# A change to a kernel

A Trainium2 kernel in Tile for eight cores. Each change is traced through the code before it is run; then its result is given, and at the end why.

## The inputs

From the reference program:

~~~python
kernel_name = 'mk_adj_resnorm_d2_adj_r2_5b0937'
~~~

The reference program's inputs, by name, type and shape, before any split over the cores:

~~~text
x: bfloat16 [16, 512, 128]
adj: bfloat16 [512, 512]
L0_gnn_W1: bfloat16 [256, 128]
L0_gnn_b1: bfloat16 [256]
L0_gnn_g1: bfloat16 [256]
L0_gnn_be1: bfloat16 [256]
L0_gnn_W2: bfloat16 [128, 256]
L0_gnn_b2: bfloat16 [128]
L0_gnn_g2: bfloat16 [128]
L0_gnn_be2: bfloat16 [128]
L1_gnn_alpha_train: bfloat16 [512]
L1_gnn_w: bfloat16 [128, 128]
L1_gnn_d: bfloat16 [128]
L1_gnn_fc_in_w: bfloat16 [128, 128]
L1_gnn_fc_in_b: bfloat16 [128]
~~~

## The kernel

This version passes the check below.

~~~python
import concourse.bass as bass
import concourse.tile as tile
from concourse import mybir
from concourse.kernels.custom_comms.operand import DstId, get_peer_info, remote_transfer
from concourse.libnrt import ArmIdentity
from math import comb
BF = mybir.dt.bfloat16
F32 = mybir.dt.float32
ALU = mybir.AluOpType
ACT = mybir.ActivationFunctionType
AX = mybir.AxisListType
EPS = 1e-5
DT = 0.125
SH = 0.125
GROUPS = [list(range(8))]
BY_LOGICAL = {ArmIdentity(k, n=128).logical: ArmIdentity(k, n=128).pa for k in range(128)}
def input_shard_spec():
    return {"x": (("core_a", "core_b", "hbm"), None, None)}
def kernel(tc, ins, outs):
    nc = tc.nc
    out = outs[0]
    V, S, P, T = nc.vector, nc.scalar, nc.gpsimd, nc.tensor
    with tc.sbuf_pool(name="c", bufs=1) as sb, tc.psum_pool(name="pm", bufs=8) as pm:
        def st(shape, dt, name):
            return sb.tile(shape, dt, name=name)
        def bank(nm, dt=F32):
            return pm.tile([128, 512 if dt == F32 else 1024], dt, name=nm, tag="bank")
        wn = st([128, 128], BF, "wn")
        vec = st([8, 128], BF, "vec")
        al = st([128, 4], BF, "al")
        A = st([128, 4, 512], BF, "A")
        X = st([128, 2, 512], BF, "X")
        w1n = st([128, 2, 128], BF, "w1n")
        w2n = st([128, 256], BF, "w2n")
        fcw = st([128, 128], BF, "fcw")
        ident = st([128, 128], BF, "ident")
        ident2 = st([128, 128], BF, "ident2")
        dI = st([128, 128], BF, "dI")
        ones = st([128, 128], BF, "ones")
        mones = st([128, 1], BF, "mones")
        Cb = st([128, 128], BF, "Cb")
        ex1 = st([128, 2, 3], F32, "ex1")
        ex2 = st([128, 3], F32, "ex2")
        ev1 = st([128, 8, 6], F32, "ev1")
        ev2 = st([128, 8, 3], F32, "ev2")
        GX2 = st([128, 8, 4, 64], BF, "GX2")
        GX3 = st([128, 8, 4, 64], BF, "GX3")
        G3 = st([128, 4, 512], BF, "G3")
        GM = st([128, 8, 9, 16], BF, "GM")
        every = [st([128, 8, 512], BF, f"every{b}") for b in range(2)]
        pid = nc.tensor.partition_id()
        pidp = nc.gpsimd.partition_id()
        PQ = st([128, 272], BF, "PQ")
        coefs = sorted({comb(k, j) for k in range(8) for j in range(k + 1)})
        sid = {c: st([128, 128], BF, f"sid{c}") for c in coefs + [9]}
        fcs = {c: st([128, 128], BF, f"fcs{c}") for c in sorted({comb(8, j) for j in range(9)})}
        with tc.collective(replica_groups=GROUPS, shared_outs=[ev1[:], ev2[:], GX2[:], GX3[:], GM[:], every[0][:], every[1][:]], sems=11) as cc, \
                tc.manual_schedule():
            S.preload_act_table_set("natural_log_exp_and_others")
            adj = ins["adj"].rearrange("(p k) m -> p k m", k=4)
            nc.sync.dma_start(A[:, 0:2, :], adj[:, 0:2, :])
            nc.scalar.dma_start(A[:, 2:4, :], adj[:, 2:4, :])
            nc.sync.dma_start(X[:], ins["x"].rearrange("b (p k) d -> p b (k d)", k=4))
            nc.sync.dma_start(w1n[:], ins["L0_gnn_W1"].rearrange("(c p) d -> p c d", c=2))
            nc.sync.dma_start(al[:], ins["L1_gnn_alpha_train"].rearrange("(p k) -> p k", k=4))
            nc.sync.dma_start(wn[:], ins["L1_gnn_w"][:, :])
            nc.sync.dma_start(vec[4:5, :], ins["L1_gnn_d"][:].unsqueeze(0))
            nc.sync.dma_start(vec[0:2, :], ins["L0_gnn_g1"].rearrange("(c p) -> c p", c=2))
            nc.sync.dma_start(vec[2:4, :], ins["L0_gnn_be1"].rearrange("(c p) -> c p", c=2))
            nc.sync.dma_start(vec[5:6, :], ins["L1_gnn_fc_in_b"][:].unsqueeze(0))
            nc.sync.dma_start(vec[6:7, :], ins["L0_gnn_g2"][:].unsqueeze(0))
            nc.sync.dma_start(vec[7:8, :], ins["L0_gnn_be2"][:].unsqueeze(0))
            V.memset(ones[:], 1.0)
            V.memset(mones[:], -1.0)
            V.memset(ex1[:], 1.0)
            V.memset(ex2[:], 1.0)
            eps = st([128, 1], F32, "eps")
            V.memset(eps[:], EPS)
            shb = st([128, 1], F32, "shb")
            V.memset(shb[:], SH)
            P.affine_select(out=ident[:], in_=ones[:], compare_op=ALU.is_equal, fill=0.0, base=0,
                            pattern=[[-1, 128]], channel_multiplier=1)
            nc.gpsimd.dma_start(fcw[:], ins["L1_gnn_fc_in_w"][:, :])
            nc.gpsimd.dma_start(w2n[:], ins["L0_gnn_W2"][:, :])
            pid16 = pidp * 16
            wide = ones[:].unsqueeze(1).to_broadcast([128, 4, 128])
            def warm(n, nm, half=False):
                wb = bank(nm)
                for _ in range(n):
                    T.matmul(wb[:], lhsT=ones[:], rhs=wide, start=True, stop=True)
                if half:
                    T.matmul(wb[:, 0:256], lhsT=ones[:], rhs=wide[:, 0:2, :], start=True, stop=True)
            warm(5, "w0", True)
            A4 = A[:].rearrange("p k (q j) -> p k j q", j=4)
            rs = st([128, 4], F32, "rs")
            junkA = st([128, 512], BF, "junkA")
            Ad = st([128, 4, 128], BF, "Ad")
            dps = bank("dps")
            ats = [bank(f"at{j}", BF) for j in range(4)]
            V.tensor_scalar(Cb[:], ident[:], 1.0 / 128, None, ALU.subtract)
            P.tensor_copy(PQ[:, 0:16], Cb[:, bass.ds(pid16, 16)])
            V.tensor_scalar(dI[:], ident[:], -1.0, None, ALU.mult)
            V.tensor_scalar(ident2[:], ident[:], 2.0, None, ALU.mult)
            sl = list(sid)
            for c in sl[:10]:
                V.tensor_scalar(sid[c][:], Cb[:], DT * c, None, ALU.mult)
            for k in range(4):
                P.affine_select(out=Ad[:, k, :], in_=A4[:, k, k, :], compare_op=ALU.is_equal, fill=0.0, base=0,
                                pattern=[[-1, 128]], channel_multiplier=1)
                if k % 2 == 0:
                    S.activation(junkA[:], A[:, k, :], ACT.Copy, accum_out=rs[:, k:k + 1])
                else:
                    V.tensor_reduce(rs[:, k:k + 1], A[:, k, :], AX.X, ALU.add)
            first = [True]
            def colsum(k):
                for j in range(4):
                    T.matmul(dps[:, j:j + 1], lhsT=A4[:, k, j, :], rhs=ones[:, 0:1], start=first[0], stop=False,
                             skip_group_check=True)
                    first[0] = False
            def tposeA(j, k):
                T.transpose(ats[j][:, k * 128:(k + 1) * 128], A4[:, k, j, :], ident[:])
            for k in range(2):
                colsum(k)
                for j in range(4):
                    tposeA(j, k)
            for k in range(2, 4):
                colsum(k)
            for j in range(4):
                T.matmul(dps[:, j:j + 1], lhsT=Ad[:, j, :], rhs=mones[:], start=False, stop=True, skip_group_check=True)
            for j in range(4):
                for k in range(2, 4):
                    tposeA(j, k)
            deg = st([128, 4], F32, "deg")
            dinv = st([128, 4], F32, "dinv")
            V.scalar_tensor_tensor(deg[:], dps[:, 0:4], 1.0, rs[:, 0:4], ALU.add, ALU.add)
            S.activation(deg[:], deg[:], ACT.Ln)
            ab = st([128, 4], F32, "ab")
            S.activation(dinv[:], deg[:], ACT.Exp, scale=-0.5)
            AT = st([128, 4, 512], BF, "AT")
            Xs = st([128, 2, 4, 128], BF, "Xs")
            Xv = X[:].rearrange("p b (k d) -> p b k d", k=4)
            dR = st([128, 4, 128], BF, "dR")
            def xs(E, b, k):
                E.tensor_scalar(Xs[:, b, k, :], Xv[:, b, k, :], dinv[:, k:k + 1], None, ALU.mult)
            def unself(k):
                P.tensor_tensor(A4[:, k, k, :], A4[:, k, k, :], ident[:], ALU.subtract)
            V.tensor_copy(AT[:, 0, :], ats[0][:, 0:512])
            for k in range(2):
                unself(k)
            for k in range(2):
                S.activation(dR[:, k, :], ident[:], ACT.Copy, scale=dinv[:, k:k + 1])
            for k in range(2, 4):
                V.tensor_scalar(dR[:, k, :], ident[:], dinv[:, k:k + 1], None, ALU.mult)
            for k in range(3):
                xs(V, 0, k)
            xs(P, 0, 3)
            S.copy(AT[:, 1, :], ats[1][:, 0:512])
            S.activation(ab[:], al[:], ACT.Exp, scale=-1.0)
            for j in range(2, 4):
                V.tensor_copy(AT[:, j, :], ats[j][:, 0:512])
            for k in range(2):
                xs(P, 1, k)
            xs(V, 1, 2)
            V.tensor_scalar(ab[:], ab[:], 1.0, 2.0 / DT, ALU.add, ALU.mult)
            xs(V, 1, 3)
            V.reciprocal(ab[:], ab[:])
            G = st([128, 4, 512], BF, "G")
            G4 = G[:].rearrange("p k (q j) -> p k j q", j=4)
            for k in range(2, 4):
                unself(k)
            drow = st([128, 512], F32, "drow")
            aggT = st([128, 2, 512], BF, "aggT")
            wT = st([128, 128], BF, "wT")
            w1T = st([128, 256], BF, "w1T")
            tp = bank("tp", BF)
            T.transpose(tp[:, 256:384], w1n[:, 0, :], ident[:])
            T.transpose(tp[:, 384:512], w1n[:, 1, :], ident[:])
            T.transpose(tp[:, 0:128], wn[:], ident[:])
            agg = [bank("agg0")]
            def agg_id(b, js=range(4)):
                for j in js:
                    T.matmul(agg[b][:, j * 128:(j + 1) * 128], lhsT=Xs[:, b, j, :], rhs=ident[:],
                             start=(j == 0), stop=False, skip_group_check=True)
            def agg_mm(b, j):
                T.matmul(agg[b][:], lhsT=Xs[:, b, j, :], rhs=AT[:, j, :], start=False, stop=(j == 3), skip_group_check=True)
            drp = bank("drp")
            agg_id(0, (0,))
            agg_mm(0, 0)
            T.matmul(drp[:], lhsT=ones[:], rhs=dR[:].rearrange("p k q -> p (k q)"), start=True, stop=True)
            agg_id(0, range(1, 4))
            for j in range(1, 4):
                agg_mm(0, j)
            S.copy(drow[:], drp[:])
            S.copy(w1T[:], tp[:, 256:512])
            for k in range(2):
                S.activation(G[:, k, :], A[:, k, :], ACT.Copy, scale=ab[:, k:k + 1])
            P.tensor_scalar(G[:, 2, :], A[:, 2, :], ab[:, 2:3], None, ALU.mult)
            asum = st([128, 2], F32, "asum")
            ahl = st([128, 2], BF, "ahl")
            def scale_agg(b):
                V.tensor_tensor_reduce(aggT[:, b, :], agg[b][:], drow[:], 1.0, 0.0, ALU.mult, ALU.add, asum[:, b:b + 1])
            fm = st([128, 1], F32, "fm")
            fb = st([128, 1], F32, "fb")
            scale_agg(0)
            V.tensor_scalar(G[:, 3, :], A[:, 3, :], ab[:, 3:4], None, ALU.mult)
            V.tensor_reduce(fm[:], fcw[:], AX.X, ALU.add)
            agg.append(bank("agg1"))
            agg_id(1)
            for j in range(4):
                agg_mm(1, j)
            h1 = {}
            bs = st([128, 2, 2, 6], F32, "bs")
            def do_w1(b):
                for c in (b, 1 - b):
                    h1[c, b] = bank(f"h1{c}{b}")
                    T.matmul(h1[c, b][:], lhsT=w1T[:, c * 128:(c + 1) * 128], rhs=aggT[:, b, :], start=True, stop=True)
            do_w1(0)
            tv = bank("tv", BF)
            T.transpose(tv[:, 0:8], vec[:], ident[0:8, 0:8])
            T.transpose(tv[:, 512:640], w2n[:, 0:128], ident[:])
            T.transpose(tv[:, 640:768], w2n[:, 128:256], ident[:])
            scale_agg(1)
            vc = st([128, 8], F32, "vc")
            ssq = st([128, 2], F32, "ssq")
            junk1 = st([128, 512], BF, "junk1")
            m2 = st([128, 1], F32, "m2")
            S.activation(junk1[:], h1[0, 0][:], ACT.Square, scale=1.0 / 32, accum_out=ssq[:, 0:1])
            S.copy(vc[:], tv[:, 0:8])
            S.copy(wT[:], tp[:, 0:128])
            dc = st([128, 1], F32, "dc")
            wTd = st([128, 128], BF, "wTd")
            do_w1(1)
            V.bn_stats(bs[:, 1, 0, :], h1[1, 0][:])
            P.tensor_tensor(asum[:, 0:1], asum[:, 0:1], asum[:, 1:2], ALU.add)
            P.tensor_copy(ahl[:, 0:1], asum[:, 0:1])
            P.tensor_tensor(ahl[:, 1:2], asum[:, 0:1], ahl[:, 0:1], ALU.subtract)
            P.tensor_scalar(dc[:], vc[:, 4:5], 0.0, 1.0, ALU.max, ALU.min)
            P.tensor_scalar(wTd[:], wT[:], dc[:], None, ALU.mult)
            smp = bank("smp")
            T.matmul(smp[:, 0:1], lhsT=w1T[:, 0:128], rhs=ahl[:, 0:1], start=True, stop=False)
            T.matmul(smp[:, 0:1], lhsT=w1T[:, 0:128], rhs=ahl[:, 1:2], start=False, stop=True)
            S.activation(junk1[:], h1[0, 1][:], ACT.Square, scale=1.0 / 32, accum_out=ssq[:, 1:2])
            S.activation(ex1[:, 0, 1:2], smp[:, 0:1], ACT.Copy, scale=1.0 / 1024)
            S.activation(m2[:], smp[:, 0:1], ACT.Square, scale=1.0 / 1024)
            xtp = bank("xtp", BF)
            for b in range(2):
                for k in range(4):
                    T.transpose(xtp[:, b * 512 + k * 128:b * 512 + (k + 1) * 128], Xv[:, b, k, :], ident[:])
            V.bn_stats(bs[:, 1, 1, :], h1[1, 1][:])
            V.bn_aggr(ex1[:, 1, 1:3], bs[:, 1].rearrange("p b s -> p (b s)"))
            V.scalar_tensor_tensor(ex1[:, 0, 2:3], ssq[:, 0:1], ssq[:, 1:2], m2[:], ALU.add, ALU.subtract)
            inc1 = cc.remote_dma_broadcast_einops(ev1[:], ex1[:].rearrange("p c s -> p (c s)"),
                                                  remote_sem=cc.sems[0], repeat="R p f -> S p R f")
            cc.wait_inc(cc.sems[0], inc1, acquire=[ev1[:]])
            hs = st([128, 2, 2, 512], BF, "hs")
            for c in range(2):
                S.activation(hs[:, c, c, :], h1[c, c][:], ACT.Copy, scale=vc[:, c:c + 1])
            V.tensor_scalar(hs[:, 1, 0, :], h1[1, 0][:], vc[:, 1:2], None, ALU.mult)
            GT = st([128, 4, 512], BF, "GT")
            gs = st([128, 2, 4, 64], BF, "gs")
            gts = [bank(f"gt{h}", BF) for h in range(2)]
            def tposeG(h):
                for jj in range(2):
                    for k in range(4):
                        o = jj * 512 + k * 128
                        T.transpose(gts[h][:, o:o + 128], G4[:, k, h * 2 + jj, :], ident[:])
            def evac_GT(h):
                (V.tensor_copy if h else S.copy)(GT[:, 2 * h:2 * h + 2, :].rearrange("p j n -> p (j n)"), gts[h][:])
            tposeG(0)
            tposeG(1)
            wp = bank("wp")
            T.matmul(wp[:, 0:128], lhsT=wT[:], rhs=wTd[:], start=True, stop=False)
            T.matmul(wp[:, 0:128], lhsT=ident[:], rhs=dI[:], start=False, stop=True)
            D = st([128, 128], BF, "D")
            S.activation(D[:], wp[:, 0:128], ACT.Copy, scale=DT)
            warm(2, "w3")
            D2 = st([128, 128], BF, "D2")
            D4 = PQ[:, 64:192]
            def Pk(k):
                o = 16 * k if k < 4 else 128 + 16 * k
                return PQ[:, o:o + 16]
            P.tensor_scalar(fb[:], vc[:, 5:6], 1.0 / SH, None, ALU.mult)
            P.tensor_tensor(fm[:], fb[:], fm[:], ALU.subtract)
            P.tensor_scalar(fm[:], fm[:], 1.0 / 128, None, ALU.mult)
            for c in fcs:
                P.tensor_scalar(fcs[c][:], fcw[:], fm[:], float(c), ALU.add, ALU.mult)
            for c in sl[10:]:
                P.tensor_scalar(sid[c][:], Cb[:], DT * c, None, ALU.mult)
            def gpow(i):
                gp = bank(f"gp{i}")
                for j in range(4):
                    for k in range(4):
                        rhs = GT[:, k, bass.ds(pid * 64, 64)] if i == 0 else gs[:, 0, k, :]
                        T.matmul(gp[:, j * 64:(j + 1) * 64], lhsT=G4[:, k, j, :], rhs=rhs, start=(k == 0), stop=(k == 3))
                return gp
            p1 = wp
            T.matmul(p1[:, 144:160], lhsT=ident[:], rhs=Pk(0), start=True, stop=False, skip_group_check=True)
            T.matmul(p1[:, 144:160], lhsT=D[:], rhs=Pk(0), start=False, stop=True, skip_group_check=True)
            T.matmul(p1[:, 160:288], lhsT=ident2[:], rhs=D[:], start=False, stop=False, skip_group_check=True)
            T.matmul(p1[:, 160:288], lhsT=D[:], rhs=D[:], start=False, stop=True, skip_group_check=True)
            warm(2, "w4")
            mv1 = st([128, 2, 2], F32, "mv1")
            sd1 = st([128, 2], F32, "sd1")
            rs1 = st([128, 2], F32, "rs1")
            mg1 = st([128, 2], F32, "mg1")
            u1 = st([128, 2], F32, "u1")
            for c in range(2):
                V.bn_aggr(mv1[:, c, :], ev1[:, :, 3 * c:3 * c + 3])
            S.activation(rs1[:], mv1[:, :, 1], ACT.Ln, bias=eps[:])
            V.tensor_tensor(mg1[:], mv1[:, :, 0], vc[:, 0:2], ALU.mult)
            evac_GT(1)
            S.activation(sd1[:], rs1[:], ACT.Exp, scale=0.5)
            S.activation(rs1[:], rs1[:], ACT.Exp, scale=-0.5)
            S.copy(Pk(1), p1[:, 144:160])
            for c in range(2):
                V.scalar_tensor_tensor(u1[:, c:c + 1], sd1[:, c:c + 1], vc[:, 2 + c:3 + c], mg1[:, c:c + 1], ALU.mult, ALU.subtract)
            hT = st([128, 2, 2, 512], BF, "hT")
            w2s = st([128, 256], BF, "w2s")
            o2 = {}
            bs2 = st([128, 2, 6], F32, "bs2")
            def relu(c, b):
                if (c, b) == (0, 1):
                    S.activation(hT[:, c, b, :], h1[c, b][:], ACT.Relu, bias=u1[:, c:c + 1], scale=vc[:, c:c + 1])
                else:
                    V.tensor_scalar(hT[:, c, b, :], hs[:, c, b, :], u1[:, c:c + 1], 0.0, ALU.add, ALU.max)
            def do_w2(b):
                o2[b] = bank(f"o2{b}")
                for c in (b, 1 - b):
                    T.matmul(o2[b][:], lhsT=w2s[:, c * 128:(c + 1) * 128], rhs=hT[:, c, b, :], start=(c == b), stop=(c != b))
            for c in range(2):
                S.activation(w2s[:, c * 128:(c + 1) * 128], tv[:, 512 + c * 128:640 + c * 128], ACT.Copy, scale=rs1[:, c:c + 1])
            relu(0, 0)
            relu(1, 0)
            relu(1, 1)
            relu(0, 1)
            xT = st([128, 2, 512], BF, "xT")
            V.tensor_scalar(xT[:, 0, :], xtp[:, 0:512], vc[:, 7:8], None, ALU.add)
            do_w2(0)
            do_w2(1)
            S.copy(D2[:], p1[:, 160:288])
            p2 = bank("p2")
            T.matmul(p2[:, 0:32], lhsT=ident[:], rhs=PQ[:, 0:32], start=True, stop=False, skip_group_check=True)
            T.matmul(p2[:, 0:32], lhsT=D2[:], rhs=PQ[:, 0:32], start=False, stop=True, skip_group_check=True)
            T.matmul(p2[:, 32:160], lhsT=ident2[:], rhs=D2[:], start=False, stop=False, skip_group_check=True)
            T.matmul(p2[:, 32:160], lhsT=D2[:], rhs=D2[:], start=False, stop=True, skip_group_check=True)
            evac_GT(0)
            S.copy(PQ[:, 32:192], p2[:, 0:160])
            S.activation(xT[:, 1, :], xtp[:, 512:1024], ACT.Identity, bias=vc[:, 7:8])
            gp0 = gpow(0)
            p3 = bank("p3")
            T.matmul(p3[:, 0:64], lhsT=ident[:], rhs=PQ[:, 0:64], start=True, stop=False)
            T.matmul(p3[:, 0:64], lhsT=D4, rhs=PQ[:, 0:64], start=False, stop=True)
            S.copy(PQ[:, 192:256], p3[:, 0:64])
            z = {}
            for b in range(2):
                for h in range(2):
                    z[b, h] = bank(f"z{b}{h}")
            def zx(b):
                for k in range(4):
                    T.matmul(z[b, k // 2][:, (k % 2) * 128:(k % 2 + 1) * 128], lhsT=xT[:, b, k * 128:(k + 1) * 128], rhs=Cb[:],
                             start=(k % 2 == 0), stop=False, skip_group_check=True)
            zx(0)
            zx(1)
            mp = bank("mp")
            def do_M(js):
                for j in js:
                    o = mp[:, j * 16:(j + 1) * 16]
                    for q in range(0, 8 - j):
                        cq = comb(q + j, j)
                        if j == 0 and q == 0:
                            cq = 9
                        T.matmul(o, lhsT=sid[cq][:], rhs=Pk(q), start=False, stop=False, skip_group_check=True)
                    T.matmul(o, lhsT=fcs[comb(8, j)][:], rhs=Pk(8 - j), start=(j == 8), stop=True, skip_group_check=True)
            do_M(range(8, 2, -1))
            V.bn_stats(bs2[:, 0, :], o2[0][:])
            V.bn_stats(bs2[:, 1, :], o2[1][:])
            V.bn_aggr(ex2[:, 1:3], bs2[:].rearrange("p b s -> p (b s)"))
            inc2 = cc.remote_dma_broadcast_einops(ev2[:], ex2[:], remote_sem=cc.sems[1], repeat="R p f -> S p R f")
            cc.wait_inc(cc.sems[1], inc2, acquire=[ev2[:]])
            os2 = st([128, 512], BF, "os2")
            V.tensor_scalar(os2[:], o2[0][:], vc[:, 6:7], None, ALU.mult)
            def Mf(j):
                return GM[:, :, j, :]
            p4 = bank("p4")
            T.matmul(p4[:, 0:16], lhsT=ident[:], rhs=Pk(4), start=True, stop=False)
            T.matmul(p4[:, 0:16], lhsT=D4, rhs=Pk(4), start=False, stop=True)
            mv2 = st([128, 2], F32, "mv2")
            s2 = st([128, 1], F32, "s2")
            mg2 = st([128, 1], F32, "mg2")
            V.bn_aggr(mv2[:], ev2[:])
            V.tensor_tensor(mg2[:], mv2[:, 0:1], vc[:, 6:7], ALU.mult)
            S.activation(s2[:], mv2[:, 1:2], ACT.Ln, bias=eps[:])
            S.activation(s2[:], s2[:], ACT.Exp, scale=-0.5)
            S.copy(gs[:, 0, :, :].rearrange("p j c -> p (j c)"), gp0[:, 0:256])
            incg2 = cc.remote_dma_broadcast_einops(GX2[:].rearrange("p r j c -> p r (j c)"), gs[:, 0].rearrange("p j c -> p (j c)"),
                                                   remote_sem=cc.sems[2], repeat="R p f -> S p R f")
            cc.wait_inc(cc.sems[2], incg2, acquire=[GX2[:]])
            S.copy(Pk(8), p4[:, 0:16])
            oT = st([128, 2, 512], BF, "oT")
            sg2 = st([128, 1], F32, "sg2")
            t2 = st([128, 1], F32, "t2")
            V.tensor_scalar(oT[:, 0, :], os2[:], mg2[:], s2[:], ALU.subtract, ALU.mult)
            V.tensor_tensor(sg2[:], s2[:], vc[:, 6:7], ALU.mult)
            V.tensor_tensor(t2[:], s2[:], mg2[:], ALU.mult)
            def late_oT():
                V.tensor_scalar(oT[:, 1, :], o2[1][:], sg2[:], t2[:], ALU.mult, ALU.subtract)
            def do_z(b):
                for k in range(4):
                    T.matmul(z[b, k // 2][:, (k % 2) * 128:(k % 2 + 1) * 128], lhsT=oT[:, b, k * 128:(k + 1) * 128], rhs=Cb[:],
                             start=False, stop=True, skip_group_check=True)
            def ln_stats(zd, za, ss, b6, ja):
                nd, na = len(zd), len(za)
                for g in range(max(nd, na)):
                    if g < nd:
                        V.bn_stats(b6[:, g, :], zd[g])
                    if g < na:
                        S.activation(ja[:], za[g], ACT.Square, scale=128 ** -0.5, accum_out=ss[:, nd + g, 1:2])
                for g in range(nd):
                    V.bn_aggr(ss[:, g, :], b6[:, g, :])
            def layernorm(zd, za, dst, shift, nm, between=None):
                nd, na = len(zd), len(za)
                ss = st([128, nd + na, 2], F32, f"ss{nm}")
                b6 = st([128, nd, 6], F32, f"b6{nm}")
                ja = st([128, 128], BF, f"ja{nm}")
                ln_stats(zd, za, ss, b6, ja)
                S.activation(ss[:, :, 1], ss[:, :, 1], ACT.Ln, bias=eps[:])
                S.activation(ss[:, :, 1], ss[:, :, 1], ACT.Exp, scale=-0.5)
                if between:
                    between()
                for g in range(max(nd, na)):
                    if g < nd:
                        V.tensor_scalar(dst(g), zd[g], ss[:, g, 1:2], shift, ALU.mult, ALU.add)
                    if g < na:
                        S.activation(dst(nd + g), za[g], ACT.Copy, bias=shift, scale=ss[:, nd + g, 1:2])
            def blk(t, i):
                return t[:, i * 128:(i + 1) * 128]
            y = st([128, 2, 4, 128], BF, "y")
            do_z(0)
            gp1 = gpow(1)
            do_M(range(2, -1, -1))
            between = [late_oT, None]
            for b in range(2):
                if b == 1:
                    do_z(1)
                layernorm([blk(z[b, 0], 0), blk(z[b, 0], 1)], [blk(z[b, 1], 0), blk(z[b, 1], 1)],
                          lambda g: y[:, b, g, :], SH, f"a{b}", between[b])
                if b == 0:
                    S.copy(gs[:, 1, :, :].rearrange("p j c -> p (j c)"), gp1[:, 0:256])
                    incg3 = cc.remote_dma_broadcast_einops(GX3[:].rearrange("p r j c -> p r (j c)"), gs[:, 1].rearrange("p j c -> p (j c)"),
                                                           remote_sem=cc.sems[3], repeat="R p f -> S p R f")
                    cc.wait_inc(cc.sems[3], incg3, acquire=[GX3[:]])
                    Ms = st([128, 144], BF, "Ms")
                    S.copy(Ms[:], mp[:, 0:144])
                    incm = cc.remote_dma_broadcast_einops(GM[:].rearrange("p r j e -> p r (j e)"), Ms[:],
                                                          remote_sem=cc.sems[10], repeat="R p f -> S p R f")
                    cc.wait_inc(cc.sems[10], incm, acquire=[GM[:]])
            U = st([128, 3, 2, 512], BF, "U")
            def do_u(i, b):
                up = bank(f"u{i}{b}")
                for j in range(4):
                    rhs = GT[:, j, :] if i == 1 else GX2[:, :, j, :]
                    T.matmul(up[:], lhsT=y[:, b, j, :], rhs=rhs, start=(j == 0), stop=(j == 3))
                if i == 1:
                    V.tensor_copy(U[:, i, b, :], up[:])
                else:
                    S.copy(U[:, i, b, :], up[:])
            def do_yT(b):
                yp = bank(f"yp{b}", BF)
                for k in range(4):
                    T.transpose(yp[:, k * 128:(k + 1) * 128], y[:, b, k, :], ident[:])
                V.tensor_copy(U[:, 0, b, :], yp[:, 0:512])
            Zp = {}
            Zs = {}
            def reg(stage, b, k):
                if (stage, b) == (0, 1):
                    return blk(Zp[stage, b, k], 0)
                return blk(Zp[stage, b, k // 2], k % 2)
            def do_m(stage, b, ks=range(4), ii=range(3)):
                own = (stage, b) == (0, 1)
                for k in ks:
                    if ii[0] == 0 and (own or k % 2 == 0):
                        Zp[stage, b, k if own else k // 2] = bank(f"Z{stage}{b}{k}")
                for i in ii:
                    for k in ks:
                        T.matmul(reg(stage, b, k), lhsT=U[:, i, b, k * 128:(k + 1) * 128], rhs=Mf(3 * stage + i),
                                 start=((own or k % 2 == 0) and i == 0), stop=(stage == 2 and i == 2), skip_group_check=True)
            def do_app(stage, b, ks=range(4)):
                for k in ks:
                    for j in range(4):
                        T.matmul(reg(stage, b, k), lhsT=G3[:, j, k * 128:(k + 1) * 128], rhs=Zs[stage + 1, b][:, j, :], start=False, stop=(j == 3),
                                 skip_group_check=True)
            def evac(stage, b):
                zs = Zs[stage, b] = st([128, 4, 128], BF, f"Zs{stage}{b}")
                V.tensor_copy(zs[:, 0:2, :].rearrange("p k e -> p (k e)"), Zp[stage, b, 0][:, 0:256])
                S.copy(zs[:, 2:4, :].rearrange("p k e -> p (k e)"), Zp[stage, b, 1][:, 0:256])
            o_sb = [st([128, 4, 128], BF, f"o_sb{b}") for b in range(2)]
            ov = out.rearrange("(r b) (p k) d -> p r b (k d)", b=2, k=4)
            def gather(b, pieces):
                flat = o_sb[b][:].rearrange("p k d -> p (k d)")
                parts = [(1, 4), (4, 8)]
                for arm in tc.SwitchCoreId([mybir.EngineType.Pool, mybir.EngineType.SP], n=128):
                    r = arm.logical % 8
                    pa0 = BY_LOGICAL[arm.logical - r]
                    for lo, hi, *sems in pieces:
                        for (q0, q1), sem in zip(parts, sems):
                            if q0 <= r < q1:
                                cc.remote_dma_fused([remote_transfer(
                                    dst_ids=[DstId(rid=pa0.rid, pnc=pa0.pnc)], dma_engine_mask=get_peer_info(arm.pa, pa0).peer_dma_mask,
                                    remote_sem=cc.sems[sem].sem, src=flat[:, lo:hi], dst=every[b][:, r, lo:hi])])
                    if r == 0:
                        for lo, hi, *sems in pieces:
                            for (q0, q1), sem in zip(parts, sems):
                                total = sum(bin(get_peer_info(BY_LOGICAL[arm.logical + q], pa0).peer_dma_mask).count("1") for q in range(q0, q1))
                                cc.wait_inc(cc.sems[sem], total, acquire=[every[b][:, q0:q1, lo:hi]], expected_ns=1500)
                                nc.sync.dma_start(ov[:, q0:q1, b, lo:hi], every[b][:, q0:q1, lo:hi])
            do_u(1, 0)
            do_yT(0)
            do_u(2, 0)
            do_u(1, 1)
            do_m(2, 0)
            evac(2, 0)
            for j in range(4):
                (P if j < 2 else V).tensor_copy(G3[:, j, :].rearrange("p (r c) -> p r c", r=8), GX3[:, :, j, :])
            do_yT(1)
            do_m(1, 0)
            do_app(1, 0)
            evac(1, 0)
            do_m(0, 0)
            do_app(0, 0)
            ss0 = st([128, 4, 2], F32, "ss0")
            b60 = st([128, 2, 6], F32, "b60")
            ja0 = st([128, 128], BF, "ja0")
            ln_stats([reg(0, 0, 0), reg(0, 0, 1)], [reg(0, 0, 2), reg(0, 0, 3)], ss0, b60, ja0)
            S.activation(ss0[:, :, 1], ss0[:, :, 1], ACT.Ln, bias=eps[:])
            S.activation(ss0[:, :, 1], ss0[:, :, 1], ACT.Exp, scale=-0.5)
            do_u(2, 1)
            for k in range(2):
                V.tensor_scalar(o_sb[0][:, k, :], reg(0, 0, k), ss0[:, k, 1:2], None, ALU.mult)
                S.activation(o_sb[0][:, k + 2, :], reg(0, 0, k + 2), ACT.Copy, scale=ss0[:, k + 2, 1:2])
            nc.sync.dma_start(ov[:, 0, 0, :], o_sb[0][:].rearrange("p k d -> p (k d)"))
            gather(0, [(0, 512, 4, 5)])
            do_m(2, 1, ii=(0, 1))
            do_m(1, 1, ii=(0, 1))
            do_m(2, 1, ii=(2,))
            evac(2, 1)
            do_m(1, 1, ii=(2,))
            do_m(0, 1, ii=(0,))
            do_app(1, 1)
            evac(1, 1)
            do_m(0, 1, ii=(1, 2))
            do_app(0, 1)
            ssf = st([128, 4, 2], F32, "ssf")
            b6f = st([128, 4, 6], F32, "b6f")
            def f_std(h):
                sv = ssf[:, 2 * h:2 * h + 2, 1]
                S.activation(sv, sv, ACT.Ln, bias=eps[:])
                S.activation(sv, sv, ACT.Exp, scale=-0.5)
            def f_norm(k):
                if k % 2 == 0:
                    V.tensor_scalar(o_sb[1][:, k, :], reg(0, 1, k), ssf[:, k, 1:2], None, ALU.mult)
                else:
                    S.activation(o_sb[1][:, k, :], reg(0, 1, k), ACT.Copy, scale=ssf[:, k, 1:2])
            V.bn_stats(b6f[:, 0, :], reg(0, 1, 0))
            S.activation(ja0[:], reg(0, 1, 1), ACT.Square, scale=128 ** -0.5, accum_out=ssf[:, 1, 1:2])
            V.bn_aggr(ssf[:, 0, :], b6f[:, 0, :])
            f_std(0)
            for k in (2, 3):
                V.bn_stats(b6f[:, k, :], reg(0, 1, k))
            f_norm(0)
            f_norm(1)
            for k in (2, 3):
                V.bn_aggr(ssf[:, k, :], b6f[:, k, :])
            f_std(1)
            f_norm(2)
            f_norm(3)
            nc.sync.dma_start(ov[:, 0, 1, :], o_sb[1][:].rearrange("p k d -> p (k d)"))
            gather(1, [(0, 256, 6, 7), (256, 512, 8, 9)])
~~~

## The check

Each version is built for the chip and then run in the instruction-level simulator with its race detector on. The run must end, and the outputs must be finite and agree with the reference within bounds. A version can fail by a data race, a semaphore race, a deadlock, NaN or inf, wrong values, a read of memory that it has not written, or a refusal by the build. The simulator fills memory that was never written with NaN and refuses most reads of bytes that still belong to an earlier tile. Tile gives a tile its slot at its first write; tiles of one tag take their slots in the order in which the code first writes them, while other ready work may be reordered; a deadlock over slots is found when the kernel is built. The race detector takes semaphore waits and drains, with what follows from them, as order. Queue order serves between TensorE's matmuls and transposes, except in the row-tile case below; on another engine it does not order a compute instruction's write after an earlier compute instruction's read, whatever the distance. It also counts as data races, when nothing orders them, two engines on one PSUM bank and 32-partition quadrant, reads included; two matmuls from different row tiles of one tiling mode into one bank and quadrant; and two Pool instructions in which different Q7 cores both read or both write the same 16 partitions, the cores being counted from each operand's start partition. A wait on an engine's compute instruction covers its earlier compute instructions. Most reads of SBUF or PSUM bytes last written under another tensor's name are refused, padding included.

## Change 1, to the kernel above

~~~diff
--- before.py
+++ after.py
@@ -56,13 +56,13 @@
         fcs = {c: st([128, 128], BF, f"fcs{c}") for c in sorted({comb(8, j) for j in range(9)})}
         with tc.collective(replica_groups=GROUPS, shared_outs=[ev1[:], ev2[:], GX2[:], GX3[:], GM[:], every[0][:], every[1][:]], sems=11) as cc, \
                 tc.manual_schedule():
-            S.preload_act_table_set("natural_log_exp_and_others")
+            S.preload_act_table_set("abs_reciprocal_sqrt_and_small")
             adj = ins["adj"].rearrange("(p k) m -> p k m", k=4)
             nc.sync.dma_start(A[:, 0:2, :], adj[:, 0:2, :])
             nc.scalar.dma_start(A[:, 2:4, :], adj[:, 2:4, :])
+            nc.sync.dma_start(al[:], ins["L1_gnn_alpha_train"].rearrange("(p k) -> p k", k=4))
             nc.sync.dma_start(X[:], ins["x"].rearrange("b (p k) d -> p b (k d)", k=4))
             nc.sync.dma_start(w1n[:], ins["L0_gnn_W1"].rearrange("(c p) d -> p c d", c=2))
-            nc.sync.dma_start(al[:], ins["L1_gnn_alpha_train"].rearrange("(p k) -> p k", k=4))
             nc.sync.dma_start(wn[:], ins["L1_gnn_w"][:, :])
             nc.sync.dma_start(vec[4:5, :], ins["L1_gnn_d"][:].unsqueeze(0))
             nc.sync.dma_start(vec[0:2, :], ins["L0_gnn_g1"].rearrange("(c p) -> c p", c=2))
@@ -76,8 +76,8 @@
             V.memset(ex2[:], 1.0)
             eps = st([128, 1], F32, "eps")
             V.memset(eps[:], EPS)
-            shb = st([128, 1], F32, "shb")
-            V.memset(shb[:], SH)
+            re = st([128, 4], F32, "re")
+            V.memset(re[:], 0.36787944117144233)
             P.affine_select(out=ident[:], in_=ones[:], compare_op=ALU.is_equal, fill=0.0, base=0,
                             pattern=[[-1, 128]], channel_multiplier=1)
             nc.gpsimd.dma_start(fcw[:], ins["L1_gnn_fc_in_w"][:, :])
@@ -133,9 +133,8 @@
             deg = st([128, 4], F32, "deg")
             dinv = st([128, 4], F32, "dinv")
             V.scalar_tensor_tensor(deg[:], dps[:, 0:4], 1.0, rs[:, 0:4], ALU.add, ALU.add)
-            S.activation(deg[:], deg[:], ACT.Ln)
             ab = st([128, 4], F32, "ab")
-            S.activation(dinv[:], deg[:], ACT.Exp, scale=-0.5)
+            S.activation(dinv[:], deg[:], ACT.Abs_reciprocal_sqrt)
             AT = st([128, 4, 512], BF, "AT")
             Xs = st([128, 2, 4, 128], BF, "Xs")
             Xv = X[:].rearrange("p b (k d) -> p b k d", k=4)
@@ -145,8 +144,8 @@
             def unself(k):
                 P.tensor_tensor(A4[:, k, k, :], A4[:, k, k, :], ident[:], ALU.subtract)
             V.tensor_copy(AT[:, 0, :], ats[0][:, 0:512])
-            for k in range(2):
-                unself(k)
+            P.tensor_tensor(ab[:], re[:], al[:], ALU.pow)
+            unself(0)
             for k in range(2):
                 S.activation(dR[:, k, :], ident[:], ACT.Copy, scale=dinv[:, k:k + 1])
             for k in range(2, 4):
@@ -155,7 +154,6 @@
                 xs(V, 0, k)
             xs(P, 0, 3)
             S.copy(AT[:, 1, :], ats[1][:, 0:512])
-            S.activation(ab[:], al[:], ACT.Exp, scale=-1.0)
             for j in range(2, 4):
                 V.tensor_copy(AT[:, j, :], ats[j][:, 0:512])
             for k in range(2):
@@ -166,7 +164,7 @@
             V.reciprocal(ab[:], ab[:])
             G = st([128, 4, 512], BF, "G")
             G4 = G[:].rearrange("p k (q j) -> p k j q", j=4)
-            for k in range(2, 4):
+            for k in (2, 1, 3):
                 unself(k)
             drow = st([128, 512], F32, "drow")
             aggT = st([128, 2, 512], BF, "aggT")
@@ -194,16 +192,16 @@
             S.copy(w1T[:], tp[:, 256:512])
             for k in range(2):
                 S.activation(G[:, k, :], A[:, k, :], ACT.Copy, scale=ab[:, k:k + 1])
-            P.tensor_scalar(G[:, 2, :], A[:, 2, :], ab[:, 2:3], None, ALU.mult)
             asum = st([128, 2], F32, "asum")
             ahl = st([128, 2], BF, "ahl")
             def scale_agg(b):
                 V.tensor_tensor_reduce(aggT[:, b, :], agg[b][:], drow[:], 1.0, 0.0, ALU.mult, ALU.add, asum[:, b:b + 1])
             fm = st([128, 1], F32, "fm")
             fb = st([128, 1], F32, "fb")
+            V.tensor_reduce(fm[:], fcw[:], AX.X, ALU.add)
             scale_agg(0)
-            V.tensor_scalar(G[:, 3, :], A[:, 3, :], ab[:, 3:4], None, ALU.mult)
-            V.tensor_reduce(fm[:], fcw[:], AX.X, ALU.add)
+            for k in range(2, 4):
+                V.tensor_scalar(G[:, k, :], A[:, k, :], ab[:, k:k + 1], None, ALU.mult)
             agg.append(bank("agg1"))
             agg_id(1)
             for j in range(4):
@@ -265,9 +263,10 @@
                         o = jj * 512 + k * 128
                         T.transpose(gts[h][:, o:o + 128], G4[:, k, h * 2 + jj, :], ident[:])
             def evac_GT(h):
-                (V.tensor_copy if h else S.copy)(GT[:, 2 * h:2 * h + 2, :].rearrange("p j n -> p (j n)"), gts[h][:])
+                S.copy(GT[:, 2 * h:2 * h + 2, :].rearrange("p j n -> p (j n)"), gts[h][:])
             tposeG(0)
             tposeG(1)
+            V.tensor_copy(GT[:, 2, :], gts[1][:, 0:512])
             wp = bank("wp")
             T.matmul(wp[:, 0:128], lhsT=wT[:], rhs=wTd[:], start=True, stop=False)
             T.matmul(wp[:, 0:128], lhsT=ident[:], rhs=dI[:], start=False, stop=True)
@@ -300,20 +299,18 @@
             T.matmul(p1[:, 160:288], lhsT=D[:], rhs=D[:], start=False, stop=True, skip_group_check=True)
             warm(2, "w4")
             mv1 = st([128, 2, 2], F32, "mv1")
-            sd1 = st([128, 2], F32, "sd1")
+            bv1 = st([128, 2], F32, "bv1")
             rs1 = st([128, 2], F32, "rs1")
             mg1 = st([128, 2], F32, "mg1")
             u1 = st([128, 2], F32, "u1")
             for c in range(2):
                 V.bn_aggr(mv1[:, c, :], ev1[:, :, 3 * c:3 * c + 3])
-            S.activation(rs1[:], mv1[:, :, 1], ACT.Ln, bias=eps[:])
+            S.activation(rs1[:], mv1[:, :, 1], ACT.Abs_reciprocal_sqrt, bias=eps[:])
             V.tensor_tensor(mg1[:], mv1[:, :, 0], vc[:, 0:2], ALU.mult)
-            evac_GT(1)
-            S.activation(sd1[:], rs1[:], ACT.Exp, scale=0.5)
-            S.activation(rs1[:], rs1[:], ACT.Exp, scale=-0.5)
+            V.scalar_tensor_tensor(bv1[:], mv1[:, :, 1], EPS, vc[:, 2:4], ALU.add, ALU.mult)
             S.copy(Pk(1), p1[:, 144:160])
             for c in range(2):
-                V.scalar_tensor_tensor(u1[:, c:c + 1], sd1[:, c:c + 1], vc[:, 2 + c:3 + c], mg1[:, c:c + 1], ALU.mult, ALU.subtract)
+                V.scalar_tensor_tensor(u1[:, c:c + 1], bv1[:, c:c + 1], rs1[:, c:c + 1], mg1[:, c:c + 1], ALU.mult, ALU.subtract)
             hT = st([128, 2, 2, 512], BF, "hT")
             w2s = st([128, 256], BF, "w2s")
             o2 = {}
@@ -334,7 +331,7 @@
             relu(1, 1)
             relu(0, 1)
             xT = st([128, 2, 512], BF, "xT")
-            V.tensor_scalar(xT[:, 0, :], xtp[:, 0:512], vc[:, 7:8], None, ALU.add)
+            V.tensor_copy(GT[:, 3, :], gts[1][:, 512:1024])
             do_w2(0)
             do_w2(1)
             S.copy(D2[:], p1[:, 160:288])
@@ -345,7 +342,7 @@
             T.matmul(p2[:, 32:160], lhsT=D2[:], rhs=D2[:], start=False, stop=True, skip_group_check=True)
             evac_GT(0)
             S.copy(PQ[:, 32:192], p2[:, 0:160])
-            S.activation(xT[:, 1, :], xtp[:, 512:1024], ACT.Identity, bias=vc[:, 7:8])
+            S.activation(xT[:].rearrange("p b n -> p (b n)"), xtp[:], ACT.Identity, bias=vc[:, 7:8])
             gp0 = gpow(0)
             p3 = bank("p3")
             T.matmul(p3[:, 0:64], lhsT=ident[:], rhs=PQ[:, 0:64], start=True, stop=False)
@@ -389,8 +386,7 @@
             mg2 = st([128, 1], F32, "mg2")
             V.bn_aggr(mv2[:], ev2[:])
             V.tensor_tensor(mg2[:], mv2[:, 0:1], vc[:, 6:7], ALU.mult)
-            S.activation(s2[:], mv2[:, 1:2], ACT.Ln, bias=eps[:])
-            S.activation(s2[:], s2[:], ACT.Exp, scale=-0.5)
+            S.activation(s2[:], mv2[:, 1:2], ACT.Abs_reciprocal_sqrt, bias=eps[:])
             S.copy(gs[:, 0, :, :].rearrange("p j c -> p (j c)"), gp0[:, 0:256])
             incg2 = cc.remote_dma_broadcast_einops(GX2[:].rearrange("p r j c -> p r (j c)"), gs[:, 0].rearrange("p j c -> p (j c)"),
                                                    remote_sem=cc.sems[2], repeat="R p f -> S p R f")
@@ -423,8 +419,7 @@
                 b6 = st([128, nd, 6], F32, f"b6{nm}")
                 ja = st([128, 128], BF, f"ja{nm}")
                 ln_stats(zd, za, ss, b6, ja)
-                S.activation(ss[:, :, 1], ss[:, :, 1], ACT.Ln, bias=eps[:])
-                S.activation(ss[:, :, 1], ss[:, :, 1], ACT.Exp, scale=-0.5)
+                S.activation(ss[:, :, 1], ss[:, :, 1], ACT.Abs_reciprocal_sqrt, bias=eps[:])
                 if between:
                     between()
                 for g in range(max(nd, na)):
@@ -531,8 +526,7 @@
             b60 = st([128, 2, 6], F32, "b60")
             ja0 = st([128, 128], BF, "ja0")
             ln_stats([reg(0, 0, 0), reg(0, 0, 1)], [reg(0, 0, 2), reg(0, 0, 3)], ss0, b60, ja0)
-            S.activation(ss0[:, :, 1], ss0[:, :, 1], ACT.Ln, bias=eps[:])
-            S.activation(ss0[:, :, 1], ss0[:, :, 1], ACT.Exp, scale=-0.5)
+            S.activation(ss0[:, :, 1], ss0[:, :, 1], ACT.Abs_reciprocal_sqrt, bias=eps[:])
             do_u(2, 1)
             for k in range(2):
                 V.tensor_scalar(o_sb[0][:, k, :], reg(0, 0, k), ss0[:, k, 1:2], None, ALU.mult)
@@ -553,8 +547,7 @@
             b6f = st([128, 4, 6], F32, "b6f")
             def f_std(h):
                 sv = ssf[:, 2 * h:2 * h + 2, 1]
-                S.activation(sv, sv, ACT.Ln, bias=eps[:])
-                S.activation(sv, sv, ACT.Exp, scale=-0.5)
+                S.activation(sv, sv, ACT.Abs_reciprocal_sqrt, bias=eps[:])
             def f_norm(k):
                 if k % 2 == 0:
                     V.tensor_scalar(o_sb[1][:, k, :], reg(0, 1, k), ssf[:, k, 1:2], None, ALU.mult)
~~~

### Trace

1. Hunks, in order.
- Preload: set becomes `abs_reciprocal_sqrt_and_small`; the `al` load moves ahead of `X` on the sync queue.
- `shb` goes; `re` [128,4] F32 is filled with 0.36787944.
- `dinv` becomes one `Abs_reciprocal_sqrt` of `deg`.
- `ab` comes from a Pool `pow`; `unself` order becomes 0, then 2, 1, 3; the ACT `Exp` of `al` goes.
- `G[:, 2, :]` moves from Pool to Vector; the `fm` reduce precedes `scale_agg(0)`.
- `gts[1]` is evacuated by two Vector copies instead of `evac_GT(1)`.
- `sd1` becomes `bv1`; `rs1` becomes one activation.
- `xT` is written whole by one ACT instruction.
- `s2`, `layernorm`, `ss0` and `f_std` use the new function.

2. Table sets. Does any `Ln` or `Exp` survive the new set? The uses were `deg`, `dinv`, `ab`, `rs1`, `sd1`, `s2`, `ss`, `ss0` and `sv`; each is removed or replaced. What remains is Copy, Square, Relu, Identity and Abs_reciprocal_sqrt. The Trainium skill (ScalarE: Activation LUTs) says cheap functions are filler in every set and that the compiler back end puts a load before every activation needing one. It warns off `Rsqrt` and `Reciprocal`; the function here is neither, and the skill does not state its accuracy. The set name itself is not shown to exist or not to; a small risk stays open.

3. Removed name. Is `shb` read anywhere? `layernorm` takes `shift` as `SH`, an immediate, and passes `bias=shift` with `ACT.Copy`. No line reads `shb`. `sd1` was read only in the `u1` loop, which now reads `bv1`.

4. `dinv`. Before: exp(-0.5 ln deg). Now 1/sqrt(|deg|), deg being 1 plus sums less the diagonal, positive where the old logarithm was finite. `deg` is written by Vector from `dps` and `rs`, then read by ACT. Same value.

5. `ab`. `P.tensor_tensor(ab[:], re[:], al[:], ALU.pow)` gives (1/e)^alpha = exp(-alpha). Vector then forms (x+1)*16 and its reciprocal, sigmoid/16, as before. Who writes the operands? `re` by `V.memset`, all four columns; `al` by its DMA, [128,4], under the same names, both earlier in code. All three operands are in SBUF, so the GpSimd ban on PSUM is not met. Shapes agree at [128,4]; the inputs are F32 and BF16, elementwise in fp32. The skill does not list `pow` for Pool; that is an open build risk. Each operand starts at partition 0, so core k touches only its own 16 partitions in this and neighbouring Pool instructions.

6. `unself` order. Could a transpose or row sum see A after the subtraction? `colsum`, `tposeA`, `Ad` and both row-sum loops read A in code before any `unself`, so Tile records write-after-read. Could a G read come before the subtraction? k=0: `unself(0)`, then `S.activation(G[:, 0, :]...)`. k=1: `unself(1)` is in the second loop, which stands before the G loop. k=2 and 3: the same loop, then the Vector G instructions. Each index 0..3 is subtracted exactly once, so G is right.

7. Vector G. `for k in range(2, 4)` reads `A[:, k, :]` and `ab[:, k:k+1]`, SBUF. `ab` was last written by `V.reciprocal`; the stale-scalar hazard of the Vector page applies to an unguarded pair, but the dependency is tracked and Tile emits the wait, with `dR`, `xs` and others in between. Start partitions are all 0. G rows 0 and 1 come from ACT, 2 and 3 from Vector: full coverage for `tposeG`. The `fm` move touches only `fcw`, loaded by a gpsimd DMA issued early; it waits for nothing later.

8. `gts[1]` evacuation. `T.transpose(gts[h][:, o:o + 128], G4[:, k, h * 2 + jj, :]...)`, h=1: jj=0 fills columns 0..511 with j=2, jj=1 fills 512..1023 with j=3. `V.tensor_copy(GT[:, 2, :], gts[1][:, 0:512])` and `GT[:, 3, :]` from 512:1024 match. Does the first copy share the bank with later TensorE writes? All eight transposes of h=1 precede it in code, and same-bank pairs of two engines are serialized within a tensor. ACT reads only `gts[0]`: `evac_GT` is now called only with 0, writing `GT[:, 0:2, :]`. So no two readers meet in one bank. `gpow(0)` reads `GT[:, 0..3, ...]` after all three writers in code.

9. Does the later release of `gts[1]` starve the `bank` tag? Live tiles at first writes, in code order:
- `wp`: h01, tv, xtp, gt0, gt1, wp = 6, since the `hs` lines released h00, h10 and h11 and `m2` released smp.
- `w3`, `w4`: 7 each time, w3 being finished before w4.
- `o20`: tv released by `w2s`, h01 by `relu(0, 1)`, gt1 by the `GT[:, 3, :]` copy, all earlier in code; live are xtp, gt0, wp, o20. `o21` makes 5.
- `p2`: D2 is copied before it; xtp, gt0, o20, o21, p2.
- `gp0`: gt0 and xtp are released by lines before it; o20, o21, gp0. Then p3; its copy precedes the z tiles.
- z tiles: 7; `mp`: 8.
- `p4`: o20 released by `os2`; o21, gp0, four z, mp, p4 = 8.
Never above 8, each release ahead in code. The Vector GT3 copy waits only on TensorE work done long before, so no cycle.

10. `xT`. `xtp` is BF [128,1024], one bank, written by eight transposes: b*512+k*128. The ACT read covers 0..1023 and writes `xT` flattened as (b n), the same layout; bias `vc[:, 7:8]` as both halves had. It is now the bank's only reader. `zx` reads xT afterwards.

11. `u1`. `bv1 = (var + EPS) * be1` with `vc[:, 2:4]`, all SBUF, [128,2] each: `mv1[:, :, 1]`, `bv1`, `vc[:, 2:4]`. Then bv1*rs1 - mg1 = be1*sqrt(var+eps) - mean*g1, the old value. `rs1` is written once by ACT, read by `u1` and by the `w2s` scale; the old sequence also ended in 1/sd. The code writes `rs1` before `w2s` reads it, so the dependency is tracked and Tile emits the wait, and Vector waits on ACT for `u1` with no wait back.

12. Other statistics. `s2`, `ss[:, :, 1]`, `ss0[:, :, 1]` and `sv` take 1/sqrt(|v + eps|), v a variance or mean square, not negative. In-place ACT elementwise, as the pair did; column 1 is filled for every g by `bn_aggr` or `accum_out` first. In `f_std(0)` only k=0 and 1 are touched, both written. Finite and equal.

13. Weighing. No ordering, slot, coverage or arithmetic fault was met. The riskiest new access is the split Vector read of `gts[1]`, closed by the `tposeG(1)` line ahead of the first copy and by ACT touching only `gts[0]`. What remains is whether the build takes Pool `pow` and the set name, which printed lines do not settle. The forecast is a pass.

Verdict before the run: it passes the check (chance of passing: 86 in 100).

### Result

The version passed the check.

## Why change 1 passed

A near version read memory that it had not written, or went out of bounds:

~~~text
concourse.bass_interp.WorkerFailure: Worker process crashed during simulation: 1 (exit code 1), 2 (exit code 1), 3 (exit code 1), 4 (exit code 1), 5 (exit code 1), 6 (exit code 1), 7 (exit code 1), 8 (exit code 1)
Worker 1 raised RuntimeError: Attempt to read data for sbuf tensor GT_374 (id: 77) accessed memory that's uninitialized
(The other workers' errors are in this exception's `raised`, and on stderr.)
~~~

From that version to this one:

~~~diff
--- before.py
+++ after.py
@@ -199,4 +199,5 @@
             fm = st([128, 1], F32, "fm")
             fb = st([128, 1], F32, "fb")
+            V.tensor_reduce(fm[:], fcw[:], AX.X, ALU.add)
             scale_agg(0)
             for k in range(2, 4):
@@ -254,5 +255,4 @@
                 S.activation(hs[:, c, c, :], h1[c, c][:], ACT.Copy, scale=vc[:, c:c + 1])
             V.tensor_scalar(hs[:, 1, 0, :], h1[1, 0][:], vc[:, 1:2], None, ALU.mult)
-            V.tensor_reduce(fm[:], fcw[:], AX.X, ALU.add)
             GT = st([128, 4, 512], BF, "GT")
             gs = st([128, 2, 4, 64], BF, "gs")
@@ -264,7 +264,8 @@
                         T.transpose(gts[h][:, o:o + 128], G4[:, k, h * 2 + jj, :], ident[:])
             def evac_GT(h):
-                (V.tensor_copy if h else S.copy)(GT[:, 2 * h:2 * h + 2, :].rearrange("p j n -> p (j n)"), gts[h][:])
+                S.copy(GT[:, 2 * h:2 * h + 2, :].rearrange("p j n -> p (j n)"), gts[h][:])
             tposeG(0)
             tposeG(1)
+            V.tensor_copy(GT[:, 2, :], gts[1][:, 0:512])
             wp = bank("wp")
             T.matmul(wp[:, 0:128], lhsT=wT[:], rhs=wTd[:], start=True, stop=False)
@@ -331,4 +332,5 @@
             relu(0, 1)
             xT = st([128, 2, 512], BF, "xT")
+            V.tensor_copy(GT[:, 3, :], gts[1][:, 512:1024])
             do_w2(0)
             do_w2(1)
@@ -368,5 +370,4 @@
                     T.matmul(o, lhsT=fcs[comb(8, j)][:], rhs=Pk(8 - j), start=(j == 8), stop=True, skip_group_check=True)
             do_M(range(8, 2, -1))
-            evac_GT(1)
             V.bn_stats(bs2[:, 0, :], o2[0][:])
             V.bn_stats(bs2[:, 1, :], o2[1][:])
~~~

`gpow(0)` is where it could most easily have broken. It reads `GT[:, k, bass.ds(pid * 64, 64)]` for k = 0..3, so all four slices of `GT` must be written ahead of it in the code. They are. `V.tensor_copy(GT[:, 2, :], gts[1][:, 0:512])` stands right after `tposeG(1)`, `V.tensor_copy(GT[:, 3, :], gts[1][:, 512:1024])` stands before `do_w2(0)`, and `evac_GT(0)`, which fills slices 0 and 1, stands before `gp0 = gpow(0)`.

The near version had one writer for slices 2 and 3, `evac_GT(1)`, placed after `do_M(range(8, 2, -1))` and so after `gpow(0)`. Its message, "Attempt to read data for sbuf tensor GT_374 ... uninitialized", names that buffer. The message does not name the reader, but the only other reader of `GT`, `do_u(1, b)`, stands after that `evac_GT(1)` in the code, which leaves the k = 2 and k = 3 matmuls of `gpow(0)`.

The deciding rule comes from the code and the message: a dependency on a write exists only where the write precedes the read in code order, so a later copy cannot protect an earlier matmul. The simulator's refusal of a read of uninitialized memory made the gap visible. Before the change, `evac_GT(1)` stood among the `rs1` lines, also ahead of `gpow(0)`.

The trace in hindsight. The forecast was right. Step 8 decided it: `gpow(0)` reads `GT` "after all three writers in code", which is exactly what the near version lacked, although step 13 credits `tposeG(1)` instead.

Step 7 is false in "with `dR`, `xs` and others in between": every Vector `dR` and `xs` line precedes `V.reciprocal(ab[:], ab[:])`. Between it and the Vector `G` lines stand the `fm` reduce and `scale_agg(0)`. The finding is unharmed. Three smaller slips change no finding either. Step 6 says "both row-sum loops", but there is one loop with an ACT branch and a Vector branch. Step 11 says "with no wait back", but ACT waits on Vector for `mv1` before `rs1` and for `u1` in `relu(0, 1)`; these waits follow code order, so they form no cycle. Step 12 says "In-place", but `s2` is computed from `mv2`.

The bank counts of step 9 recount correctly (6, 7, 4 and 5, 5, 3, 7, 8, 8). The pass settles the doubts left open in steps 2 and 5 for build and simulator: the set name and Pool `pow` are accepted. Neither was run on a chip.

To carry over. When an evacuation copy out of PSUM is split or moved, list every slice that the first reader takes and find a writer of each one above that reader in the code.
